# A change to a kernel

A Trainium2 kernel in raw Bass. Each change is traced through the code before it is run; then its result is given, and at the end why.

## The inputs

From the reference program:

~~~python
kernel_name = 'mk_xattn_ffn_d1_seqx_r2_6bf6b0'
~~~

The reference program's inputs, by name, type and shape:

~~~text
x: float32 [32, 512, 512]
ctx_1024: float32 [32, 512, 512]
L0_ffn_W_exp: float32 [512, 2048]
L0_ffn_b_exp: float32 [2048]
L0_ffn_up_weights: float32 [11, 1024, 2, 2]
L0_ffn_up_bias: float32 [2048]
L0_ffn_down_weights: float32 [11, 1024, 2, 2]
L0_ffn_W_con: float32 [2048, 512]
L0_ffn_b_con: float32 [512]
L0_ffn_down_bias: float32 [512]
~~~

## The kernel

This version passes the check below. Parts that the changes do not touch are left out, as marked.

~~~python
import concourse.bass as bass
from concourse import mybir
from contextlib import ExitStack
def xattn_ffn_program(nc, x_in, ctx_in, w_exp, b_exp, up_w, up_bias, down_w, w_con, b_con, down_bias, out):
    f32 = mybir.dt.float32
    f32r = mybir.dt.float32r
    i32 = mybir.dt.int32
    ALU = mybir.AluOpType
    ACT = mybir.ActivationFunctionType
    P = 128
    B, S, D = x_in.shape
    H = w_exp.shape[1]
    KD = D // P
    KH = H // P
    LOW = 7
    HIGH = up_w.shape[0] - LOW
    PAIRS = KH // 2
    E = P // KH
    R = P // E
    G = 4
    Q = 32
    J = 4
    T = B * S // (J * P)
    STEPS_PER_BATCH = S // (Q * J)
    DECAY = 0.9
    EPS = 1e-5
    U = T // 2
# ... lines 28 to 31 left out
    NX = 16
# ... lines 33 to 46 left out
    def token_rows(a):
        return a.rearrange("b s d -> (b s) d").rearrange("(g t j i) d -> g t i j d", g=G, t=T, j=J, i=Q)
    x_rows, ctx_rows, out_rows = token_rows(x_in), token_rows(ctx_in), token_rows(out)
    w1_dram = nc.dram_tensor("w1_products", (PER, P, 4 * P), f32, kind="Internal").ap()
    up_dram = nc.dram_tensor("up_low_folded", (KH, P, D), f32, kind="Internal").ap()
    w2_dram = nc.dram_tensor("w2_split", (NP, P, 2, 2, D), f32, kind="Internal").ap()
    es = ExitStack()
    with es:
        def sb(name, shape, dt=f32, stack=es):
            return stack.enter_context(nc.sbuf_tensor(name, shape, dt))
        def sem(name):
            return es.enter_context(nc.semaphore(name))
        fold = ExitStack()
        wexp = sb("wexp", [P, KD, H], stack=fold)
        WT = sb("WT", [P, KH, D], stack=fold)
        wcon = sb("wcon", [P, KH, D], stack=fold)
        Z = sb("Z", [P, KH, D], stack=fold)
        HX = sb("HX", [P, 2, R, P], stack=fold)
        LX = sb("LX", [P, 2, KH, P], stack=fold)
        half = sb("half", [P, KH * P // 2], stack=fold)
        sel = sb("sel", [P, HIGH + 2, 2, P], stack=fold)
        fold.close()
        over = ExitStack()
        W1f = sb("W1f", [P, KH, KD, P], stack=over)
        sb("gap_wt", [P, 32 * P], stack=over)
        csrc_a = sb("csrc_a", [P, 32 * P], f32r, stack=over)
        csrc_b = sb("csrc_b", [P, 32 * P], f32r, stack=over)
        sb("gap_wcon", [P, 80 * P], stack=over)
        parts_up = sb("parts_up", [P, 8 * P], f32r, stack=over)
        sb("gap_hx", [P, 60 * P], stack=over)
        sel_parts = sb("sel_parts", [P, 2, 2, P], f32r, stack=over)
        top_sel = sb("top_sel", [P, 4, 2, P], f32r, stack=over)
        stmp = sb("stmp", [P, 2, 4, 2 * P], stack=over)
        over.close()
        sums = ExitStack()
        sb("gap_next_x", [P, 304 * P], stack=sums)
        w2x = sb("w2x", [P, 4, 2, D], f32r, stack=sums)
        sums.close()
        folded = ExitStack()
        low_folded = sb("low_folded", [P, KH, D], stack=folded)
        folded.close()
        early = ExitStack()
        w2s = sb("w2s", [P, KH, D], f32r, stack=early)
        early.close()
        ghi = sb("ghi", [P, 2, 4, J * P], f32r)
        glo = sb("glo", [P, 2, 4, J * P], f32r)
        raw = sb("raw", [P, 2, KD, J * P])
        w1r = sb("w1r", [P, RING, 2, 2 * P], f32r)
        w2r = sb("w2r", [P, 2, 2, 2, D], f32r)
        g32 = sb("g32", [P, 4, J * P])
        st = sb("st", [P, 3, J * P])
        sb("gap_steady", [P, D])
        xop = sb("xop", [P, NM, 2, 2, J * P], f32r)
        xs1 = sb("x1", [P, 2 * J, D])
        neg_ident = sb("neg_ident", [P, P], f32r)
        sb("gap_sel", [P, D - P])
        xs = [sb("x0", [P, 2 * J, D]), xs1]
        kv = sb("kv", [P, J, D])
        kvT = sb("kvT", [P, D // Q, Q])
        decay = sb("decay", [P, D])
        bias_row = sb("bias_row", [P, D])
        ident = sb("ident", [P, P])
        scr = sb("scr", [P, 8 * P])
        carry = sb("carry", [P, D // Q])
        keep = sb("keep", [P, T + 1], i32)
# ... lines 112 to 124 left out
        same_e = scr[:, 128:128 + E]
# ... lines 126 to 131 left out
        bias_tmp = kvT[:, :, :].rearrange("p b i -> p (b i)")
        gelu_even = scr[:, 576:576 + KH]
        rank_matrix = scr[:, 768:768 + P]
        def rank_major(a):
            return a.rearrange("p (e r) -> p r e", e=E)
        def flat(a):
            return a.rearrange("p a b -> p (a b)")
        low_src = [flat(Z[:, 0:8, :]), flat(wcon[:, 8:16, :])]
        low_parts = [csrc_a[:, :], csrc_b[:, :]]
        low_rows = [a.rearrange("k (s n) -> k s n", s=2)
                    for a in (Z[0:KH, 8, 0:4 * P], flat(LX[:, 1, 0:4, :])[0:KH])]
        low_lanes = [flat(a)[0:KH, 0:6 * P].rearrange("k (n m) -> k n m", m=P)
                     for a in (Z[:, 14:16, :], wcon[:, 0:2, :])]
        top_src = [flat(Z[:, 10:12, :]), flat(WT[:, 8:10, :])]
        top_parts = [parts_up[:, :], csrc_a[:, 8 * P:16 * P]]
        top_choice = flat(HX[:, 0, 0:8, :]).rearrange("p (o b m) -> p o b m", o=4, b=2)
        part_choice = flat(HX[:, 0, 8:12, :]).rearrange("p (s b m) -> p s b m", s=2, b=2)
# ... lines 149 to 157 left out
        bias_loaded = sem("bias_loaded")
        wexp_loaded = [sem(f"wexp_loaded{c}") for c in range(4)]
# ... lines 160 to 165 left out
        ident_ready = sem("ident_ready")
        sel_zero = sem("sel_zero")
        sel_ready = sem("sel_ready")
        const_ready = sem("const_ready")
        const_base = sem("const_base")
        neg_ready = sem("neg_ready")
        mask_ready = sem("mask_ready")
        sel_rounded = sem("sel_rounded")
        parts_zeroed = [sem("parts_up_zeroed"), sem("parts_dn_zeroed")]
# ... lines 175 to 178 left out
        low_matrix_ready = sem("low_matrix_ready")
# ... lines 180 to 189 left out
        fold_made = sem("fold_made")
# ... lines 191 to 199 left out
        top_zeroed = sem("top_zeroed")
        top_sel_ready = sem("top_sel_ready")
        sel_padded = sem("sel_padded")
        lanes_ready = sem("lanes_ready")
        up_stored = sem("up_stored")
# ... lines 205 to 215 left out
        carry_saved = sem("carry_saved")
# ... lines 217 to 243 left out
        def moved_by(u):
            return u * (MOVES * NX)
        def turned_by(t, j):
            return (t - 2) * J + j
        def wait(eng, semaphore, value):
            if isinstance(value, int) and value <= 0:
                return
            eng.wait_ge(semaphore, value)
        block = es.enter_context(nc.Block())
        def supers(eng, body):
# ... lines 254 to 261 stand in the diff
        FOLD += [("tokens", i, "act") for i in range(2)]
        FOLD += [("high_dn", r, "act") for r in range(R - 3, R)]
        FOLD += [("tokens", i, "act") for i in range(2, J)]
        FOLD += [("turn_low", q, "act") for q in range(KH // 4)]
        FOLD += [("back", k, "act") for k in range(10)]
        FOLD += [("tokens", i, "act") for i in range(J, J + 2)]
        FOLD += [("back", k, "act") for k in range(10, KH)]
        FOLD += [("tokens", i, "act") for i in range(J + 2, 2 * J)]
        FOLD += [("low_dn", k, "split" if k % 2 else "act") for k in range(KH)]
        kept_count, kept_so_far = [], {"act": 0, "dve": 0}
        for _, _, who in FOLD:
# ... lines 273 to 275 left out
        def wait_kept(eng, kind, i):
            who, count = kept_count[fold_at(kind, i)]
            eng.wait_ge(fold_kept[who], count)
        def fold_at(kind, i):
            return [(a, b) for a, b, _ in FOLD].index((kind, i))
# ... lines 281 to 285 left out
        LOWS = LOW - 1
        WHOLE = range(2)
        PARTED = range(LOWS - 2, LOWS)
        PARTS = len(PARTED) + 1
        PLAIN = range(len(WHOLE), PARTED[0])
        def low_part(dn, stage, lane):
            rows, off, n = src_place(stage)
            return low_parts[dn][lane:lane + rows, off:off + n].rearrange("q (b x) -> q b x", b=2)
# ... lines 294 to 296 left out
        def parts_zero(dn):
            first, last = src_place(PARTED[0])[1], sum(src_place(PARTED[-1])[1:])
            return low_parts[dn][:, first:last].bitcast(f32)
        def spreads(dn, stage):
            return dn * (LOWS + HIGH) + stage + 1
        SPREAD_ORDER = (list(range(LOWS + HIGH)), [*range(PARTED[0]), *range(LOWS, LOWS + HIGH), *PARTED])
        def spread_count(dn, stage):
            return dn * (LOWS + HIGH) + SPREAD_ORDER[dn].index(stage) + 1
        UP_DONE = LOWS + HIGH
        ALL_DONE = 2 * UP_DONE
        def path_stage(eng, cur, prev, coef, stage):
            lanes, outer = coef.shape[0], coef.shape[1]
            return eng.tensor_tensor(out=cur.rearrange("p (o a l) -> p o a l", o=outer, a=2),
                                     in0=prev.rearrange("p (o l) -> p o l", o=outer).unsqueeze(2)
                                     .to_broadcast([lanes, outer, 2, 1 << stage]), in1=coef, op=ALU.mult)
        def top_part(dn, lane):
            return top_parts[dn][lane:lane + 4].rearrange("q (b x) -> q b x", b=2)
        def top_whole(dn):
            return top_src[dn][0:4].rearrange("q (x b) -> q b x", b=2)
        TOP_PLACE = ((4, 0, 1, 2), (0, 1, 2, 3))
        TOPS = len(TOP_PLACE[0])
        TOP_FREED = (None, PARTED[0] - 1, PARTED[0], LOWS - 1)
        def w1_columns(w, r):
            return w[:, :, :, r * E:(r + 1) * E].rearrange("p k c e -> p c k e")
        Zd = Z[:, :, :].rearrange("p a b -> p (a b)").rearrange("p (c h) -> p c h", c=KD)
        def kept(kind, i, bank):
            whole = bank[:, :]
            if kind == "WT":
                return WT[:, i, :], whole
            if kind == "low_up":
                return low_folded[:, i, :], whole
            if kind == "high_up":
                return w1_columns(W1f, i), whole.rearrange("p (c k e) -> p c k e", c=KD, e=E)
            if kind == "turn_high":
                return HX[:, 1, 4 * i:4 * i + 4, :].rearrange("p a b -> p (a b)"), whole
            if kind == "high_dn":
                return Zd[:, :, :].rearrange("p c (k r e) -> p c k r e", k=KH, r=R)[:, :, :, i, :],\
                    whole.rearrange("p (c k e) -> p c k e", c=KD, e=E)
            if kind == "turn_low":
                return LX[:, 1, 4 * i:4 * i + 4, :].rearrange("p a b -> p (a b)"), whole
            if kind == "tokens":
                return raw[:, i // J, :, :].rearrange("p c (g j i) -> p c g j i", g=G, j=J)[:, :, :, i % J, :],\
                    whole.rearrange("p (c g i) -> p c g i", c=KD, g=G)
            assert kind == "back"
            return wcon[:, i, :], whole
# ... lines 342 to 351 left out
        def w2_space_free(eng, i):
            slot, use = W2_USE[i]
            if use:
                eng.wait_ge(w2_stored[slot], use * NX)
            elif slot in W2_W1F:
                eng.wait_ge(w1_lo, NG * (W2_W1F[slot] % NP + 1))
            elif slot == W2_APART:
                eng.wait_ge(w1_lo, NG)
            elif slot == 5:
                eng.wait_ge(w1_lo, NG * (NP - 1))
            elif slot == 12:
                eng.wait_ge(w1_lo, NG * NP)
        def wait_w2_stored(eng, k):
            slot, use = W2_USE[W2_ORDER.index(k)]
            eng.wait_ge(w2_stored[slot], (use + 1) * NX)
# ... lines 367 to 378 left out
                return W1f[:, p, :, :].rearrange("p (m c) n -> p m (c n)", m=2)
            if g == 1:
                return W1f[:, p + NP, 2:4, :].rearrange("p (m c) n -> p m (c n)", m=1)
            return stmp[:, n % 2, :, :]
        def ctx_rows_of(h):
            return raw[:, 1, :, :] if h else kv[:, :, :]
        def x_source(m):
            h, c = ((0, 0), (0, 2), (0, 0), (0, 0), (1, 0), (1, 2), (0, 2))[m]
            return raw[:, h, c:c + 2, :]
        def by_token(a):
# ... lines 389 to 398 stand in the diff
                  .then_inc(low_loaded[dn], NX)
        LOW_LOADS = 1 + LOWS - len(WHOLE)
        def load_top(eng, weights, dn):
            eng.dma_start(top_src[dn][0:4], weights[LOW - 1].rearrange("(o n) a b -> o (n a b)", o=4))\
               .then_inc(top_loaded[dn], NX)
        def load_high(eng, weights, dn):
            for b in range(HIGH):
                rows, off, n = src_place(b)
                top = KH >> (b + 1)
                src = weights[LOW + b].rearrange("(i l e n) x y -> i e l (n x y)", i=top, e=E, n=R)
                dst = high_src[dn][0:rows, off:off + n].rearrange("q (l n) -> q l n", l=1 << b)
                for i in range(top):
                    eng.dma_start(dst[i * E:(i + 1) * E], src[i]).then_inc(high_loaded[dn], NX)
        def store_last_row(eng, j, groups):
            end = U - 1
            eng.wait_ge(yb_out, end * (NP * J) + ((NP - 1) * J + j + 1))
            eng.dma_start(out_rows[groups, end * 2 + 1, :, j, :],
                          xs[end % 2][Q * groups.start:Q * groups.stop, J + j, :]).then_inc(out_stored, NX)
        turned_out = kv[:, :, :].rearrange("p j d -> p (j d)").rearrange("p (c q n) -> p c q n", q=G, n=P)
        def move_xT(eng, h, q, moved):
            for g in range(G):
                eng.dma_start(raw[Q * q:Q * q + Q, h, :, g * P:(g + 1) * P],
                              turned_out[Q * g:Q * g + Q, :, q, :]).then_inc(moved, NX)
        @block.sync
        def _(sp):
            def load_tokens(dst, h, rows, t, loaded):
                for j in range(J):
                    sp.dma_start(dst[:, J * h + j, :], rows[:, t, :, j, :]).then_inc(loaded, NX)
            wexp_src = w_exp.rearrange("(c p) h -> p c h", p=P)
# ... lines 428 to 433 stand in the diff
            load_high(sp, up_w, 0)
            load_tokens(xs[0], 0, x_rows, 0, x_loaded[0])
            load_tokens(xs[0], 1, x_rows, 1, x_loaded[1])
            for k in range(KH):
                who, count = kept_count[fold_at("low_up", k)]
                sp.wait_ge(fold_kept[who], count)
                sp.dma_start(up_dram[k], low_folded[:, k, :]).then_inc(up_stored, NX)
            load_top(sp, down_w, 1)
            up_src = up_dram.rearrange("k (e r) d -> (k e) (r d)", e=E)
            sp.wait_ge(up_stored, KH * NX)
            for q in range(4):
                cols = slice(q * R * D // 4, (q + 1) * R * D // 4)
                sp.dma_start(flat(Z[:, :, :])[:, cols], up_src[:, cols]).then_inc(z_loaded[q], NX)
            load_tokens(raw[:, 1, :, :], 0, ctx_rows, 1, ctx_loaded[1])
            wcon_src = w_con.rearrange("(k e r) d -> (k e) (r d)", e=E, r=R)
            sp.wait_ge(coef_spread, spread_count(1, LOWS - 1))
            for part in range(2):
                cols = slice(part * R * D // 2, (part + 1) * R * D // 2)
                sp.dma_start(flat(wcon[:, :, :])[:, cols], wcon_src[:, cols]).then_inc(wcon_loaded[part], NX)
            def load_w1(n, slot):
# ... lines 454 to 551 left out
                        sp.wait_ge(d_done, u * (NP * 2 * J) + p * (2 * J))
                        load_w2((p + 1) % NP, first)
            supers(sp, body)
            end = U - 1
            for j in range(J):
                store_last_row(sp, j, slice(0, G // 2))
            sp.wait_ge(out_stored, end * (2 * J * NX) + 2 * J * NX)
            sp.wait_ge(last_stored, J * NX)
        @block.gpsimd
        def _(pool):
            nc.gpsimd.memset(ident[:, :], 0.0).then_inc(ident_zero, 1)
# ... lines 563 to 569 stand in the diff
                    v = a[0:rows, bit, :].rearrange("q (a b) -> q a b", b=1 << stage)
                    nc.gpsimd.affine_select(out=v, in_=v, compare_op=ALU.not_equal, fill=1.0, base=bit,
                                            pattern=[[-1, P >> stage], [0, 1 << stage]], channel_multiplier=2)\
                        .then_inc(sel_ready, 1)
            def choose_high(b):
                top = KH >> (b + 1)
                for bit in range(2):
                    v = sel[0:E * top, b, bit, :].rearrange("q (i t l e) -> q i t l e", t=2, l=1 << b, e=E)[:, :, bit]
                    nc.gpsimd.affine_select(out=v, in_=v, compare_op=ALU.not_equal, fill=1.0, base=0,
                                            pattern=[[-E, top], [0, 1 << b], [-1, E]], channel_multiplier=1)\
# ... lines 580 to 586 stand in the diff
            for bit in range(2):
# ... lines 588 to 597 stand in the diff
            nc.gpsimd.memset(neg_half[:, :], -0.5).then_inc(neg_ready, 1)
            nc.gpsimd.memset(eps[:, :], EPS).then_inc(neg_ready, 1)
            pool.wait_ge(bias_loaded, 4 * NX)
            nc.gpsimd.tensor_tensor(out=bias_row[:, :], in0=bias_row[:, :], in1=bias_tmp, op=ALU.add)\
                .then_inc(bias_row_ready, 1)
            pool.wait_ge(fold_made, fold_at("low_up", KH - 1) + 1)
            nc.gpsimd.memset(top_parts[1].bitcast(f32), 0.0).then_inc(top_zeroed, 1)
            def high_matrix(dn):
                pool.wait_ge(path_product, ALL_DONE if dn else UP_DONE)
                pool.wait_ge(mask_ready, 1)
                if dn:
                    pool.wait_ge(coef_spread, ALL_DONE)
                nc.gpsimd.tensor_tensor(
                    out=HX[:, dn, :, :].rearrange("p r (k e) -> p r k e", e=E),
                    in0=high_full.rearrange("p (r k) -> p r k", r=R).unsqueeze(3).to_broadcast([P, R, KH, E]),
                    in1=same_e.unsqueeze(1).unsqueeze(1).to_broadcast([P, R, KH, E]), op=ALU.mult)\
# ... lines 614 to 628 left out
            def add_bias(t, h, x, js=range(J)):
                for j in js:
                    pool.wait_ge(xn_ready, t * J + (j + 1))
                    nc.gpsimd.tensor_tensor(out=x[:, J * h + j, :], in0=x[:, J * h + j, :], in1=bias_row[:, :],
# ... lines 633 to 653 left out
            pool.wait_ge(low_matrix_ready, 2)
# ... lines 655 to 691 left out
            def body(u, x):
                for h in range(2):
                    rstd_rows(u * 2 + h)
                    rstd_gated(u * 2 + h)
                    add_bias(u * 2 + h, h, x)
            for u in range(1, U):
                body(u, xs[u % 2])
            end = U - 1
            pool.wait_ge(ya_out, U * J)
            for j in range(J):
# ... lines 702 to 708 stand in the diff
            def fold_step(kind, i):
                n = fold_at(kind, i)
                bank = ps_f[n % 3]
                if kind == "low_dn":
                    act.wait_ge(fold_made, n + 1)
                    w2_space_free(act, i)
                    act.activation(w2_slot(i)[:, 0, :], bank[:, :], ACT.Copy).then_inc(hi_split, 1)
                    if i % 2:
                        act.wait_ge(hi_taken, i // 2 + 1)
                        act.activation(w2_slot(i - 1)[:, 1, :], ps_f[(n - 1) % 3][:, :], ACT.Copy)\
                           .then_inc(fold_kept["act"], 1)
                elif FOLD[n][2] == "act":
                    act.wait_ge(fold_made, n + 1)
                    act.activation(*kept(kind, i, bank), ACT.Copy).then_inc(fold_kept["act"], 1)
            def square(u, h):
                act.wait_ge(ctx_loaded[h], (u + 1) * (J * NX))
                act.activation(ctx_rows_of(h), ctx_rows_of(h), ACT.Square).then_inc(squared, 1)
            def coefs_hi(dn, stage):
                act.wait_ge(low_loaded[dn], LOW_LOADS * NX)
                act.wait_ge(parts_zeroed[dn], 1)
                act.activation(low_part(dn, stage, 0), low_whole(dn, stage), ACT.Copy).then_inc(coef_hi, 1)
            def weights_hi(n, groups=range(NG)):
# ... lines 731 to 735 left out
                for g in groups:
# ... lines 737 to 740 left out
                    act.activation(w1_stage(n, g)[:, :, 0, :], w1_group(n, g), ACT.Copy).then_inc(w1_hi, 1)
            def tokens_hi(u, m, first):
# ... lines 743 to 750 left out
                    if first:
                        wait_kept(act, "tokens", 2 * J - 1)
                    else:
                        act.wait_ge(xT_moved[1], moved_by(u))
                else:
                    act.wait_ge(xsum_ready, u * 4 + {3: 1, 4: 2, 2: 3, 6: 4}[m])
                act.activation(xop[:, XPOS[m], 0, :, :], x_source(m), ACT.Copy).then_inc(xhi_ready, 1)
            def top_hi(dn):
                act.wait_ge(top_loaded[dn], NX)
                act.wait_ge(top_zeroed, dn + 1)
# ... lines 761 to 780 stand in the diff
            act.wait_ge(path_product, UP_DONE)
            act.wait_ge(mask_ready, 1)
            for e in range(E):
                last = act.activation(HX[:, 0, :, :].rearrange("p r (k e) -> p r k e", e=E)[:, :, :, e],
                                      high_full.rearrange("p (r k) -> p r k", r=R), ACT.Copy, scale=same_e[:, e:e + 1])
            last.then_inc(high_matrix_ready, 1)
            for r in range(R):
                fold_step("high_up", r)
                if r == 6:
                    square(0, 1)
                    act.wait_ge(coef_spread, ALL_DONE)
                    act.activation(neg_ident[:, :], ident[:, :], ACT.Copy, scale=-1.0).then_inc(neg_ident_ready, 1)
                if r == 13:
                    act.wait_ge(bcol_turned, 1)
                    act.activation(bcol, ps[4][:, 256:256 + 2 * KH], ACT.Copy).then_inc(bcol_kept, 1)
# ... lines 796 to 800 left out
            act.activation(yb, ps[4][:, 256:256 + KH], ACT.Copy).then_inc(yb_kept, 1)
            act.wait_ge(high_matrix_ready, 2)
            act.activation(rank_matrix.rearrange("p (r e) -> p r e", e=E), rank_major(ident[:, :]), ACT.Copy)\
# ... lines 804 to 850 left out
            def body(u, par, first, last):
                def copy(p, i, bank, m):
                    act.wait_ge(m_done, u * PER + (p * NM + m + 1))
                    act.activation(st[:, i, :], bank[:, :], ACT.Copy).then_inc(copied, 1)
# ... lines 855 to 864 left out
                def round_g(p, q, n):
# ... lines 866 to 868 left out
                    act.activation(ghi[:, p % 2, q, :], g32[:, q, :], ACT.Copy).then_inc(ghi_ready, 1)
                for p in range(NP):
# ... lines 871 to 875 left out
                    if first and p == 2:
                        square(u + 1, 1)
# ... lines 878 to 885 left out
                    if first and p == 0:
# ... lines 887 to 895 left out
                        act.activation(gelu_bias[:, :], ps_yb[:, 0:KH], ACT.Copy).then_inc(gelu_bias_ready, 1)
# ... lines 897 to 906 left out
                    if first and p == 1:
                        square(u + 1, 0)
# ... lines 909 to 914 left out
                    if p == 0 and not first and not last:
                        square(u + 1, 0)
                    if p == 1 and not first and not last:
                        square(u + 1, 1)
# ... lines 919 to 925 left out
                    else:
                        gelu_direct(p, 3, p + NP)
                        gelu_summed(p, 2, p)
                        round_g(p, 2, 4)
                        round_g(p, 3, 4)
                    if ahead:
                        tokens_hi(u + 1, 5, False)
            supers(act, body)
            for j in range(J):
                store_last_row(act, j, slice(G // 2, G))
# ... lines 936 to 953 stand in the diff
                    order = "p (l a o) -> p o a l"
                if not first and stage >= PARTED[0]:
                    order = "p (o l a) -> p o a l"
                return a.rearrange(order, o=outer, a=2, l=1 << stage)
            def path_products(dn, first, stages, places, full, spare, outer):
                prev = None
                for stage in range(stages):
                    n = outer << (stage + 1)
                    cur = (full if (stages - 1 - stage) % 2 == 0 else spare)[:, 0:n]
                    bank, col = places[stage]
                    dve.wait_ge(coef_spread, spread_count(dn, first + max(stage, PARTED[0] - 1)))
# ... lines 965 to 977 left out
            def lane_rows(dn):
                dve.wait_ge(low_loaded[dn], LOW_LOADS * NX)
                for stage in WHOLE:
# ... lines 981 to 985 left out
            def coefs_lo(dn, stages=PARTED):
                for stage in stages:
                    i = stage - PARTED[0]
                    dve.wait_ge(coef_hi, dn * PARTS + i + 1)
                    nc.vector.tensor_tensor(out=low_part(dn, stage, Q), in0=low_whole(dn, stage),
                                            in1=low_part(dn, stage, 0).bitcast(f32), op=ALU.subtract)\
                        .then_inc(coef_lo, 1)
            def top_lo(dn):
                dve.wait_ge(coef_hi, dn * PARTS + PARTS)
                nc.vector.tensor_tensor(out=top_part(dn, Q), in0=top_whole(dn), in1=top_part(dn, 0).bitcast(f32),
                                        op=ALU.subtract).then_inc(coef_lo, 1)
            def low_products(dn):
                if dn:
                    dve.wait_ge(low_matrix_ready, 1)
                path_products(dn, 0, LOWS, LOW_PLACE, half[:, :], flat(LX[:, dn, :, :]), KH)
            def top_products(dn):
                dve.wait_ge(path_product, spreads(dn, LOWS - 1))
                for c, bank in enumerate(TOP_PLACE[dn]):
                    dve.wait_ge(top_spread, dn * TOPS + c + 1)
                    whole, paths = LX[:, dn, 4 * c:4 * c + 4, :], half[:, 2 * c * P:2 * (c + 1) * P]
                    coef = spread_view(ps[bank][:, :], 0, LOW - 1, KH // 4)
                    if dn:
                        last = nc.vector.tensor_tensor(
                            out=whole.rearrange("p o (r a e) -> p o a e r", r=R, a=2),
                            in0=paths.rearrange("p (o e r) -> p o e r", o=KH // 4, r=R).unsqueeze(2)
                            .to_broadcast([P, KH // 4, 2, E // 2, R]),
                            in1=coef.rearrange("p o a (e r) -> p o a e r", r=R), op=ALU.mult)
                    else:
                        last = path_stage(nc.vector, flat(whole), paths, coef, LOW - 1)
                last.then_inc(low_matrix_ready, 1)
            def high_products(dn):
                if dn:
                    dve.wait_ge(high_matrix_ready, 1)
                path_products(dn, LOWS, HIGH, HIGH_PLACE, high_full, high_half, R)
            def fold_step(kind, i):
                n = fold_at(kind, i)
                bank = ps_f[n % 3]
                if kind == "low_dn":
                    if i % 2 == 0:
                        return
                    dve.wait_ge(hi_split, i + 1)
                    nc.vector.tensor_tensor(out=w2_slot(i)[:, 1, :], in0=bank[:, :], in1=w2_slot(i)[:, 0, :].bitcast(f32),
                                            op=ALU.subtract).then_inc(fold_kept["dve"], 1)
                elif FOLD[n][2] == "dve":
                    dve.wait_ge(fold_made, n + 1)
                    nc.vector.tensor_copy(*kept(kind, i, bank)).then_inc(fold_kept["dve"], 1)
# ... lines 1032 to 1036 left out
            turned = kv[:, :, :].rearrange("p j d -> p (j d)").rearrange("p (b j i) -> p b j i", j=J, i=Q)
            def scan_chunk(t, h, j):
# ... lines 1039 to 1048 left out
                dve.wait_ge(carry_saved, n + 1)
                nc.vector.scalar_tensor_tensor(out=kvT[:, :, 0], in0=carry[:, :], scalar=DECAY, in1=kvT[:, :, 0],
# ... lines 1051 to 1053 left out
                nc.vector.tensor_tensor_scan(out=flat, data0=decay[:, :], data1=flat, initial=0.0,
                                             op0=ALU.mult, op1=ALU.add).then_inc(scanned, 1)
                dve.wait_ge(scanned, n + 1)
                if j < J - 1:
                    nc.vector.tensor_copy(carry[:, :], kvT[:, :, Q - 1]).then_inc(carry_saved, 1)
                else:
                    nc.vector.tensor_scalar(carry[:, :].bitcast(i32), kvT[:, :, Q - 1].bitcast(i32),
                                            keep[:, bass.ds(t, 1)], None, ALU.bitwise_and).then_inc(carry_saved, 1)
# ... lines 1062 to 1123 left out
            def token_sum(u, i, first=False):
                r11, r12 = raw[:, 0, 0:2, :], raw[:, 1, 0:2, :]
                r21, r22 = raw[:, 0, 2:4, :], raw[:, 1, 2:4, :]
                if i == 0:
                    if first:
                        wait_kept(dve, "tokens", 2 * J - 1)
                    else:
                        dve.wait_ge(xT_moved[1], moved_by(u))
                    dve.wait_ge(xlo_ready, u * NM + 1)
                if i in (1, 2, 3):
                    dve.wait_ge(xsum_ready, u * 4 + i)
                if i == 2:
# ... lines 1136 to 1152 stand in the diff
            lane_rows(1)
            coefs_lo(1)
            dve.wait_ge(const_ready, 2)
            dve.wait_ge(bias_row_ready, 1)
            for j in range(J):
                scan_chunk(0, 0, j)
            stats1(0, 0, xs[0], range(J))
            high_products(0)
            dve.wait_ge(mean1_ready, J)
            stats1(0, 1, xs[0], range(J), means=False)
# ... lines 1163 to 1370 left out
        def _(pe):
            pe.wait_ge(ident_ready, 1)
            def spread(dn):
# ... lines 1374 to 1381 left out
                def whole_spread(place, stage):
                    bank, col = place
                    n = 2 << stage
                    for i in range(n):
                        at = col + i * KH
                        last = nc.tensor.matmul(ps[bank][:, at:at + KH], low_lanes[dn][:, n - 2 + i, :], ident[0:KH, 0:KH],
                                                start=True, stop=True)
                    last.then_inc(coef_spread, 1)
                def parted_spread(place, stage):
                    rows, off, n = src_place(stage)
                    bank = place[0]
                    for c in range(n // 1024):
                        for bit in range(2):
                            at = off + bit * (n // 2) + c * 512
                            last = nc.tensor.matmul(ps[bank + c][:, :], sel_parts[:, stage - PARTED[0], bit, :],
# ... lines 1397 to 1399 left out
                def top(cs):
                    pe.wait_ge(top_sel_ready, 4)
                    pe.wait_ge(coef_lo, dn * PARTS + PARTS)
                    for c in cs:
                        if dn:
                            pe.wait_ge(path_product, spreads(dn, LOWS - 1))
                        elif TOP_FREED[c] is not None:
                            pe.wait_ge(path_product, spreads(dn, TOP_FREED[c]))
                        for bit in range(2):
                            last = nc.tensor.matmul(ps[TOP_PLACE[dn][c]][:, :], top_sel[:, c, bit, :],
                                                    top_parts[dn][:, bit * 512:(bit + 1) * 512],
                                                    start=(bit == 0), stop=(bit == 1))
                        last.then_inc(top_spread, 1)
                def low(stages):
                    pe.wait_ge(low_loaded[dn], LOW_LOADS * NX)
                    for stage in stages:
                        if dn:
                            pe.wait_ge(path_product, max(stage, 3) + 1)
                        if stage in WHOLE:
                            pe.wait_ge(lanes_ready, 3 * dn + 2 * stage + 1)
                            whole_spread(LOW_PLACE[stage], stage)
                        elif stage in PARTED:
                            i = stage - PARTED[0]
                            pe.wait_ge(sel_rounded, 2)
                            pe.wait_ge(coef_lo, dn * PARTS + i + 1)
                            parted_spread(LOW_PLACE[stage], stage)
                        else:
                            pe.wait_ge(sel_ready, 2 * (LOWS - stage))
                            stage_spread(low_src[dn], LOW_PLACE[stage], stage, HIGH + stage - PLAIN[0], "q (o l a b) -> q o a l b")
                def high(stages):
                    pe.wait_ge(high_loaded[dn], HIGH_LOADS * NX)
                    pe.wait_ge(sel_ready, 2 * (len(PARTED) + len(PLAIN) + HIGH))
                    if dn:
                        pe.wait_ge(path_product, UP_DONE)
                    for b in stages:
                        stage_spread(high_src[dn], HIGH_PLACE[b], b, b, "q (l o a b) -> q o a l b")
                return low, high, top
            def fold_step(kind, i):
                n = fold_at(kind, i)
                bank = ps_f[n % 3]
                if n >= 3:
                    who, count = kept_count[n - 3]
                    pe.wait_ge(fold_kept[who], count)
                if kind == "low_up":
                    nc.tensor.matmul(bank[:, :], LX[:, 0, i, :], WT[:, i, :], start=True, stop=True)\
                        .then_inc(fold_made, 1)
                    return
                if kind == "low_dn":
                    k = W2_ORDER[i]
                    wait_kept(pe, "back", k)
                    nc.tensor.matmul(bank[:, :], LX[:, 1, k, :], wcon[:, k, :], start=True, stop=True)\
                        .then_inc(fold_made, 1)
                    if i % 2:
                        pe.wait_ge(neg_ident_ready, 1)
                        pe.wait_ge(hi_split, i)
                        nc.tensor.matmul(ps_f[(n - 1) % 3][:, :], neg_ident[:, :], w2_slot(i - 1)[:, 0, :],
                                         start=False, stop=True, skip_group_check=True).then_inc(hi_taken, 1)
                    return
                if kind == "tokens":
                    pe.wait_ge(xn_ready, i + 1)
                for c in range(4):
                    o = bank[:, c * P:(c + 1) * P]
                    block_c = slice(c * P, (c + 1) * P)
                    if kind == "WT":
                        last = nc.tensor.transpose(o, wexp[:, c, i * P:(i + 1) * P], ident[:, :])
                    elif kind == "high_up":
                        last = nc.tensor.matmul(o, Z[:, i, block_c], HX[:, 0, i, :], start=True, stop=True)
                    elif kind == "turn_high":
                        last = nc.tensor.transpose(o, HX[:, 1, 4 * i + c, :], ident[:, :])
                    elif kind == "high_dn":
                        last = nc.tensor.matmul(o, wcon[:, i, block_c], HX[:, 1, i, :], start=True, stop=True)
                    elif kind == "turn_low":
                        last = nc.tensor.matmul(o, LX[:, 1, 4 * i + c, :], rank_major(ident[:, :]), start=True, stop=True)
                    elif kind == "tokens":
                        last = nc.tensor.transpose(o, kv[:, i % J, block_c], ident[:, :])
                    elif kind == "back":
                        last = nc.tensor.transpose(o, Zd[:, c, i * P:(i + 1) * P], ident[:, :])
# ... lines 1477 to 1495 stand in the diff
            spread_low_dn(range(PARTED[0]))
            spread_high_dn(range(HIGH))
            pe.wait_ge(high_matrix_ready, 1)
            for r in range(R):
                if r % 4 == 0:
                    pe.wait_ge(z_loaded[r // 4], NX)
                fold_step("high_up", r)
                if r == 3:
                    spread_low_dn(PARTED)
                if r == 9:
                    spread_top_dn((0, 1, 2, 3))
                if r == 11:
                    pe.wait_ge(path_product, ALL_DONE)
                    pe.wait_ge(bias_loaded, 4 * NX)
                    nc.tensor.transpose(ps[4][:, 256:256 + 2 * KH], bias_rows, ident[0:2 * KH, 0:2 * KH])\
# ... lines 1511 to 1528 left out
            pe.wait_ge(low_matrix_ready, 2)
# ... lines 1530 to 1683 left out
~~~

## The check

Each version is built for the chip and then run in the instruction-level simulator with its race detector on. The run must end, and the outputs must be finite and agree with the reference within bounds. A version can fail by a data race, a semaphore race, a deadlock, NaN or inf, wrong values, a read of memory that it has not written, or a refusal by the build. The simulator fills memory that was never written with NaN and refuses most reads of bytes that still belong to an earlier tile. The race detector takes semaphore waits and drains, with what follows from them, as order. Queue order serves between TensorE's matmuls and transposes, except in the row-tile case below; on another engine it does not order a compute instruction's write after an earlier compute instruction's read, whatever the distance. It also counts as data races, when nothing orders them, two engines on one PSUM bank and 32-partition quadrant, reads included; two matmuls from different row tiles of one tiling mode into one bank and quadrant; and two Pool instructions in which different Q7 cores both read or both write the same 16 partitions, the cores being counted from each operand's start partition. A wait on an engine's compute instruction covers its earlier compute instructions. Most reads of SBUF or PSUM bytes last written under another tensor's name are refused, padding included.

## Change 1, to the kernel above

~~~diff
--- before.py
+++ after.py
@@ -254,8 +254,10 @@
             body(0, 0, first=True, last=False)
             for u in range(1, U):
                 body(u, u % 2, first=False, last=(u == U - 1))
-        FOLD = [("WT", k, "dve" if k in (1, 3) else "act") for k in range(KH)]
-        FOLD += [("low_up", k, "act") for k in range(KH)]
+        FOLD = [("WT", k, "act") for k in range(12)]
+        FOLD += [("low_up", k, "act") for k in range(KH // 2)]
+        FOLD += [("WT", k, "act") for k in range(12, KH)]
+        FOLD += [("low_up", k, "act") for k in range(KH // 2, KH)]
         FOLD += [("high_up", r, "act") for r in range(R)]
         FOLD += [("turn_high", q, "act") for q in range(R // 4)]
         FOLD += [("high_dn", r, "act") for r in range(R - 3)]
@@ -389,10 +391,11 @@
             return a.rearrange("p (g j i) -> p g j i", g=G, i=Q)
         def by_chunk(a):
             return a.rearrange("p (j g i) -> p g j i", g=G, i=Q)
-        def load_coefs(eng, weights, dn):
+        def load_lanes(eng, weights, dn):
             eng.dma_start(low_rows[dn], weights[0:len(WHOLE)].rearrange("s (k n) a b -> k s (n a b)", k=KH))\
                .then_inc(low_loaded[dn], NX)
-            for stage in range(len(WHOLE), LOWS):
+        def load_stages(eng, weights, dn, stages):
+            for stage in stages:
                 rows, off, n = src_place(stage)
                 src = weights[stage].rearrange("(k q l) a b -> q k (l a b)", k=KH, q=rows)
                 eng.dma_start(low_src[dn][0:rows, off:off + n].rearrange("q (k n) -> q k n", k=KH), src)\
@@ -428,6 +431,7 @@
             def load_wexp(q):
                 part = slice(q * H // 4, (q + 1) * H // 4)
                 sp.dma_start(wexp[:, :, part], wexp_src[:, :, part]).then_inc(wexp_loaded[q], NX)
+            load_stages(sp, up_w, 0, reversed(PARTED))
             for q in range(4):
                 load_wexp(q)
             load_tokens(kv, 0, ctx_rows, 0, ctx_loaded[0])
@@ -563,7 +567,7 @@
             pool.wait_ge(ident_zero, 1)
             nc.gpsimd.affine_select(out=ident[:, :], in_=ident[:, :], compare_op=ALU.not_equal, fill=1.0, base=0,
                                     pattern=[[-1, P]], channel_multiplier=1).then_inc(ident_ready, 1)
-            pool.wait_ge(sel_zero, 1)
+            nc.gpsimd.memset(parts_zero(1), 0.0).then_inc(parts_zeroed[1], 1)
             def choose(a, stage):
                 rows = (P // 2) >> stage
                 for bit in range(2):
@@ -580,7 +584,7 @@
                         .then_inc(sel_ready, 1)
             nc.gpsimd.memset(sel_parts[:, :, :, :].bitcast(f32), 0.0).then_inc(sel_padded, 1)
             nc.gpsimd.memset(top_sel[:, :, :, :].bitcast(f32), 0.0).then_inc(sel_padded, 1)
-            pool.wait_ge(sel_zero, 2)
+            pool.wait_ge(sel_zero, 1)
             for stage in reversed(PARTED):
                 choose(part_choice[:, stage - PARTED[0]], stage)
             v = top_choice[0:Q].rearrange("q o b (h m) -> q o b h m", h=2)
@@ -588,10 +592,11 @@
                 nc.gpsimd.affine_select(out=v[:, :, bit, bit, :], in_=v[:, :, bit, bit, :], compare_op=ALU.not_equal,
                                         fill=1.0, base=0, pattern=[[-1, 4], [0, P // 2]], channel_multiplier=1)\
                     .then_inc(top_sel_ready, 1)
+            pool.wait_ge(sel_zero, 2)
             for stage in reversed(PLAIN):
                 choose(sel[:, HIGH + stage - PLAIN[0]], stage)
-            load_coefs(pool, down_w, 1)
-            nc.gpsimd.memset(parts_zero(1), 0.0).then_inc(parts_zeroed[1], 1)
+            load_lanes(pool, down_w, 1)
+            load_stages(pool, down_w, 1, range(len(WHOLE), LOWS))
             load_high(pool, down_w, 1)
             for b in range(HIGH):
                 choose_high(b)
@@ -702,7 +707,8 @@
                 pool.dma_start(out_rows[:, end * 2, :, j, :], xs[end % 2][:, j, :]).then_inc(last_stored, NX)
         @block.scalar
         def _(act):
-            load_coefs(act, up_w, 0)
+            load_lanes(act, up_w, 0)
+            load_stages(act, up_w, 0, PLAIN)
             load_top(act, up_w, 0)
             act.dma_start(bias_rows[0:KH, :], b_exp.rearrange("(k p) -> k p", p=P)).then_inc(bias_loaded, NX)
             act.dma_start(bias_rows[KH:2 * KH, :], up_bias.rearrange("(k p) -> k p", p=P)).then_inc(bias_loaded, NX)
@@ -761,20 +767,33 @@
                 act.activation(top_part(dn, 0), top_whole(dn), ACT.Copy).then_inc(coef_hi, 1)
             act.wait_ge(ident_ready, 1)
             act.activation(scr[:, 1016:1024], ident[:, 0:8], ACT.Gelu)
-            for k in range(KH):
-                if k == KH // 2:
-                    for stage in PARTED:
-                        coefs_hi(0, stage)
-                    top_hi(0)
-                    act.dma_start(bias_row[:, :], b_con.partition_broadcast(P)).then_inc(bias_loaded, NX)
-                    act.dma_start(bias_tmp, down_bias.partition_broadcast(P)).then_inc(bias_loaded, NX)
-                    for stage in PARTED:
-                        coefs_hi(1, stage)
+            for stage in PARTED:
+                coefs_hi(0, stage)
+            act.wait_ge(sel_padded, 2)
+            act.wait_ge(sel_ready, 2 * len(PARTED))
+            for lane in (0, Q):
+                act.activation(sel_parts[lane:lane + Q], part_choice[0:Q], ACT.Copy).then_inc(sel_rounded, 1)
+            act.dma_start(bias_row[:, :], b_con.partition_broadcast(P)).then_inc(bias_loaded, NX)
+            act.dma_start(bias_tmp, down_bias.partition_broadcast(P)).then_inc(bias_loaded, NX)
+            fold_step("WT", 0)
+            top_hi(0)
+            fold_step("WT", 1)
+            act.wait_ge(top_sel_ready, 2)
+            for lane in (0, Q):
+                act.activation(top_sel[lane:lane + Q], top_choice[0:Q], ACT.Copy).then_inc(top_sel_ready, 1)
+            for k in range(2, 10):
                 fold_step("WT", k)
-            for k in range(KH):
+            for stage in PARTED:
+                coefs_hi(1, stage)
+            for k in range(10, 12):
+                fold_step("WT", k)
+            for k in range(KH // 2):
                 fold_step("low_up", k)
-                if k == 1:
-                    square(0, 0)
+            for k in range(12, KH):
+                fold_step("WT", k)
+            square(0, 0)
+            for k in range(KH // 2, KH):
+                fold_step("low_up", k)
             top_hi(1)
             act.dma_start(hc_up, up_w[LOW:LOW + HIGH].rearrange("s (m p) a b -> p s m (a b)", p=P))\
                .then_inc(coef_loaded, NX)
@@ -936,18 +955,8 @@
         @block.vector
         def _(dve):
             nc.vector.memset(HX[0:Q, 0, 0:12, :], 0.0).then_inc(sel_zero, 1)
+            nc.vector.memset(parts_zero(0), 0.0).then_inc(parts_zeroed[0], 1)
             nc.vector.memset(sel[:, :, :, :], 0.0).then_inc(sel_zero, 1)
-            nc.vector.memset(decay[:, :], DECAY).then_inc(const_base, 1)
-            nc.vector.memset(keep[:, :], -1).then_inc(const_base, 1)
-            nc.vector.memset(carry[:, :], 0.0).then_inc(carry_saved, 1)
-            nc.vector.memset(parts_zero(0), 0.0).then_inc(parts_zeroed[0], 1)
-            nc.vector.memset(top_parts[0].bitcast(f32), 0.0).then_inc(top_zeroed, 1)
-            dve.wait_ge(const_base, 2)
-            nc.vector.memset(decay[:, :].rearrange("p (b i) -> p b i", i=Q)[:, :, 0:1], 0.0).then_inc(const_ready, 1)
-            nc.vector.memset(keep[:, STEPS_PER_BATCH - 1:T:STEPS_PER_BATCH], 0).then_inc(const_ready, 1)
-            dve.wait_ge(ident_ready, 1)
-            nc.vector.reduce_sum(same_e, ident[:, :].rearrange("p (k e) -> p e k", e=E), axis=mybir.AxisListType.X)\
-                .then_inc(mask_ready, 1)
             def spread_view(a, first, stage, outer):
                 order = "p (o a l) -> p o a l"
                 if not first and stage in WHOLE:
@@ -1136,17 +1145,18 @@
                     dve.wait_ge(xlo_ready, u * NM + (XPOS[3] + 1))
                 out, a, b = ((r11, r12, r11), (r12, r22, r12), (r11, r22, r11), (r21, r21, r11))[i]
                 nc.vector.tensor_tensor(out=out, in0=a, in1=b, op=ALU.subtract).then_inc(xsum_ready, 1)
-            for k in range(KH // 4):
-                fold_step("WT", k)
-            dve.wait_ge(sel_padded, 2)
-            dve.wait_ge(sel_ready, 2 * len(PARTED))
-            nc.vector.tensor_copy(sel_parts[0:Q], part_choice[0:Q]).then_inc(sel_rounded, 1)
             lane_rows(0)
-            nc.vector.tensor_copy(sel_parts[Q:2 * Q], part_choice[0:Q]).then_inc(sel_rounded, 1)
+            nc.vector.memset(top_parts[0].bitcast(f32), 0.0).then_inc(top_zeroed, 1)
             coefs_lo(0)
-            dve.wait_ge(top_sel_ready, 2)
-            for lane in (0, Q):
-                nc.vector.tensor_copy(top_sel[lane:lane + Q], top_choice[0:Q]).then_inc(top_sel_ready, 1)
+            nc.vector.memset(decay[:, :], DECAY).then_inc(const_base, 1)
+            nc.vector.memset(keep[:, :], -1).then_inc(const_base, 1)
+            nc.vector.memset(carry[:, :], 0.0).then_inc(carry_saved, 1)
+            dve.wait_ge(const_base, 2)
+            nc.vector.memset(decay[:, :].rearrange("p (b i) -> p b i", i=Q)[:, :, 0:1], 0.0).then_inc(const_ready, 1)
+            nc.vector.memset(keep[:, STEPS_PER_BATCH - 1:T:STEPS_PER_BATCH], 0).then_inc(const_ready, 1)
+            dve.wait_ge(ident_ready, 1)
+            nc.vector.reduce_sum(same_e, ident[:, :].rearrange("p (k e) -> p e k", e=E), axis=mybir.AxisListType.X)\
+                .then_inc(mask_ready, 1)
             top_lo(0)
             low_products(0)
             top_products(0)
@@ -1477,19 +1487,27 @@
                 last.then_inc(fold_made, 1)
             spread_low, spread_high, spread_top = spread(0)
             spread_low_dn, spread_high_dn, spread_top_dn = spread(1)
+            spread_low(WHOLE)
+            for k in range(12):
+                if k % 4 == 0:
+                    pe.wait_ge(wexp_loaded[k // 4], NX)
+                if k == 2:
+                    spread_low(PLAIN)
+                if k == 4:
+                    spread_low(PARTED)
+                if k == 6:
+                    spread_top((0, 1))
+                if k == 8:
+                    spread_top((2,))
+                if k == 10:
+                    spread_top((3,))
+                fold_step("WT", k)
+            pe.wait_ge(low_matrix_ready, 1)
             for k in range(KH):
                 if k == KH // 2:
-                    spread_low(range(LOWS))
-                if k % 4 == 0:
-                    pe.wait_ge(wexp_loaded[k // 4], NX)
-                if k == 3 * KH // 4:
-                    spread_top((0, 1))
-                if k == 3 * KH // 4 + 2:
-                    spread_top((2,))
-                fold_step("WT", k)
-            spread_top((3,))
-            pe.wait_ge(low_matrix_ready, 1)
-            for k in range(KH):
+                    pe.wait_ge(wexp_loaded[3], NX)
+                    for i in range(12, KH):
+                        fold_step("WT", i)
                 wait_kept(pe, "WT", k)
                 fold_step("low_up", k)
             spread_high(range(HIGH))
~~~

### Trace

1. The diff in order:
- FOLD: all WT steps go to act. The order is WT 0-11, low_up 0-7, WT 12-15, low_up 8-15. It touches `ps_f`, `fold_made`, `fold_kept`, `WT`, `low_folded` and `wexp`.
- `load_coefs` splits into `load_lanes` and `load_stages` (`low_loaded`).
- sync: the PARTED stages of up_w are loaded ahead of wexp.
- gpsimd: `parts_zero(1)` moves early, the `sel_zero` waits move, and the down loads follow.
- scalar, head: `load_lanes` plus PLAIN.
- scalar, body: the sel_parts and top_sel copies arrive from DVE, and WT/low_up are interleaved.
- vector, head: `decay`, `keep`, `carry`, `same_e` and the top_parts zero move later.
- vector, later: the WT steps and the sel copies are removed.
- tensor: the spreads move among WT 0-11, WT 12-15 run inside the low_up loop, and the wait on `wexp_loaded[3]` moves there.

2. Constants. `for c in range(4)` with 128-column blocks fills a 512-wide bank, so D=512 and KD=4. Four wexp quarters of four k each give KH=16 and H=2048, hence E=8 and R=16. LOWS=6, WHOLE=0,1, PLAIN=2,3, PARTED=4,5, PARTS=3.

3. `low_loaded[0]`: lanes 1, PLAIN 2 and PARTED 2 make 5. `LOW_LOADS = 1 + LOWS - len(WHOLE)` is 5. The waits ask for the full 5*NX, so two issuing queues do no harm. `low_loaded[1]` is 1+4=5. The count closes.

4. Fold order. PE runs WT 0-11, low_up 0-7, then at `k == KH // 2` WT 12-15, then low_up 8-15. Act runs WT 0, 1, 2-9, 10-11, low_up 0-7, WT 12-15, low_up 8-15. Both match FOLD. n is 0-11, 12-19, 20-23, 24-31. low_up 15 is still n=31, so gpsimd's wait of 32 before the `top_parts[1]` memset is unchanged. No count disagrees.

5. Addresses in units of P fp32 elements, from the stacked allocations. fold: wexp 0-64, WT 64-128, wcon 128-192, Z 192-256, HX 256-288, LX 288-320, half 320-328, sel 328-340. over: W1f 0-64, gap to 96, csrc_a 96-128, csrc_b 128-160, gap to 240, parts_up 240-248, gap to 308, sel_parts 308-312, top_sel 312-320. `low_folded` is allocated after `sums.close()` and is the first tensor of its own stack, [P, 16, 512], so it lies at 0-64, over wexp.

6. Does a WT copy destroy low_parts[0], which is csrc_a over WT 8-15? `spread_low(PARTED)` is issued at PE k=4. WT 8 and above are copied only after `fold_made`, which comes from later PE instructions. The Trainium skill says matmuls complete in program order, so this closes.

7. Early `parts_zero(1)`: it writes columns of csrc_b within 128-160, in wcon's region. The printed wcon loads come after `coef_spread`, and `lane_rows(1)` and `coefs_hi(1)` come later, the latter behind `parts_zeroed[1]`. Nothing printed conflicts.

8. Deadlock between act and DVE? Act's `coefs_hi(0)` needs `parts_zeroed[0]` (DVE's second memset) and the loads. sel_parts needs `sel_padded` 2 and `sel_ready` 4, which gpsimd supplies, the latter after `sel_zero` 1. `top_hi(0)` needs `top_zeroed` 1, set by DVE after `lane_rows(0)`, which is shown waiting on the loads; its remaining lines are left out. PE `spread_top((0, 1))` at k=6 needs `coef_lo` 3, so DVE `top_lo(0)`, which waits `coef_hi` 3 from `top_hi(0)`, issued by act before WT 1. It also needs `top_sel_ready` 4: two from gpsimd and two from act before WT 2. All are reached. No cycle in the printed lines.

9. Now the moved WT 12-15. PE reads `wexp[:, c, i * P:(i + 1) * P]`, at address 16c+i. For i=12..15 that is 12-16, 28-32, 44-48 and 60-64. Does low_up 0-7 touch these? Its act copy writes `low_folded[:, i, :]` at 4i to 4i+4. low_up 0 is 0-4, low_up 3 is 12-16, low_up 7 is 28-32. So low_up 3 covers the c=0 blocks of WT 12-15, and low_up 7 the c=1 blocks, before those transposes are issued.

10. The order at low_up 3 (n=15). The third quarter, `wexp[:, :, part]` for q=3, is columns 1536-2047 of each chunk, so that DMA also writes 12-16. Its completion is `wexp_loaded[3]`. Act copies low_up 3 after `act.wait_ge(fold_made, n + 1)`, 16. PE up to n=15 has waited only `wexp_loaded[0]`, `[1]` and `[2]`, through `pe.wait_ge(wexp_loaded[k // 4], NX)` at k=0, 4, 8. The new `pe.wait_ge(wexp_loaded[3], NX)` stands at k=8, after low_up 7. Could another chain carry it? `low_matrix_ready` comes from coefficient loads, sel masks and spreads. `low_loaded[0]` covers DMAs issued earlier on sync, and the Trainium skill's DMA page says completion is not FIFO per issuing engine. No printed chain includes quarter 3. Two writes to bytes 12-16 of each partition, one by DMA and one by ScalarE, are therefore unordered.

11. A second unordered pair. WT 12 (n=20) waits for the keeping of n=17, low_up 5. Its c=1 transpose reads 28-29, while act's low_up 7 copy (n=19) waits only `fold_made` 20, which precedes WT 12. PE read and ScalarE write have no order.

12. Beyond order, low_up 3's copy is ordered before WT 12 (n=17 kept covers n=15). So WT 12's c=0 read of 12-13 finds bytes last written as `low_folded`, unless the late DMA overwrote them. That is wrong W_exp data. It comes after step 10's access.

13. Before the change every WT transpose, and the wait on all four quarters, preceded low_up 0 on PE. So low_folded's overlay on wexp was ordered through `fold_made`. The interleave removes exactly that.

14. The remaining moves: `decay`, `keep` and `carry` are written in DVE order ahead of `scan_chunk`, whose shown waits include `const_ready` and `carry_saved`. `same_e` still signals `mask_ready`, awaited by act and gpsimd. Nothing there fails earlier.

15. Ranking: the earliest fault is low_up 3's write against the quarter-3 wexp DMA, unordered whatever the timing. The low_up 7/WT 12 race and WT 12's read of bytes now named low_folded follow. The forecast is a data race, with wrong W_exp data as the nearest alternative.

Verdict before the run: it fails with a data race (chance of passing: 3 in 100).

### Result

The version failed with a data race.

~~~text
RaceCondition: Single-core race (core 0)
WRITE(low_folded) without proper synchronization with prior op WRITE(wexp) that updates wexp_loaded3 to 16, but this WRITE only waited on wexp_loaded3 >= 0. The prior op is SDMA packets on HWDGE queue of SP (qSPDynamicHW) engines 0,1,2,3,4,5,6,7,8,9,10,11,12,13,14,15 (#5 on engine 0).
Prior Instruction I-57 :  SP DMACopy out=[dt.float32@wexp_set+1536:[[8192, 128], [2048, 4], [1, 512]]] in=[dt.float32@in_L0_ffn_W_exp_dram_set+1536:[[2048, 128], [262144, 4], [1, 512]]] queue=qSPDynamicHW mode=Copy oob_is_err=True cce_op=AluOpType.bypass single_packet=False ant_dge_precooked=True  update:S[wexp_loaded3]+=16
Current Instruction I-4404 : ACT Activation wait:S[fold_made]>=16 out=[dt.float32@low_folded_set+1536:[[8192, 128], [1, 512]]] in=[dt.float32@ps5_set:[[512, 128], [1, 512]], 0, 1, 0] func=ActivationFunctionType.Copy  update:S[fold_kept_act]++1
~~~

## Trying a fix

Step 10 found it: I-4404 with `fold_made` >= 16 is low_up 3's copy, and I-57 is the quarter-3 load behind `wexp_loaded3`; both begin at element 1536. Storing low_up 0-7 outside quarter 3 also cures steps 11 and 12 and keeps the interleave.

~~~diff
--- before.py
+++ after.py
@@ -322,4 +322,5 @@
             return w[:, :, :, r * E:(r + 1) * E].rearrange("p k c e -> p c k e")
         Zd = Z[:, :, :].rearrange("p a b -> p (a b)").rearrange("p (c h) -> p c h", c=KD)
+        FOLDED_AT = [s for s in range(KH) if s % 4 < 3] + [s for s in range(KH) if s % 4 == 3]
         def kept(kind, i, bank):
             whole = bank[:, :]
@@ -327,5 +328,5 @@
                 return WT[:, i, :], whole
             if kind == "low_up":
-                return low_folded[:, i, :], whole
+                return low_folded[:, FOLDED_AT[i], :], whole
             if kind == "high_up":
                 return w1_columns(W1f, i), whole.rearrange("p (c k e) -> p c k e", c=KD, e=E)
@@ -442,5 +443,5 @@
                 who, count = kept_count[fold_at("low_up", k)]
                 sp.wait_ge(fold_kept[who], count)
-                sp.dma_start(up_dram[k], low_folded[:, k, :]).then_inc(up_stored, NX)
+                sp.dma_start(up_dram[k], low_folded[:, FOLDED_AT[k], :]).then_inc(up_stored, NX)
             load_top(sp, down_w, 1)
             up_src = up_dram.rearrange("k (e r) d -> (k e) (r d)", e=E)
~~~

Slot s lies in wexp quarter s % 4. low_up 0-7 now fill slots 0, 1, 2, 4, 5, 6, 8 and 9, whose loads and transposes precede their `fold_made`. Slots 3, 7, 11 and 15 come at low_up 12-15, after WT 15. The store uses the same permutation, so `up_dram` keeps its order and no count or space changes. The risk is a left-out reader of `low_folded` or a second fault hidden by this one. Chance of passing: 83 in 100.

The patched version passed the check.

The run confirms that moving the slots suffices; the patched version was not run on a chip. The patch cures the fault: the copies of low_up 0-7 no longer touch quarter 3, and the copies that do wait for `fold_made` counts that PE reaches only after WT 15. It adds no wait and no space, and gives up nothing of the interleave. The forecast's risk of a left-out reader did not show. The slot order and the matching store were tested only together.

## Why change 1 failed

The rule, from the check's text and the message: a write needs an order after an earlier write to its bytes by a DMA or another engine, and semaphore waits and drains, with what follows from them, give that order. Before the change that order came through `fold_made`, since PE waited for all four quarters before low_up 0.

A chip can be harmed too (not run). The low_up 3 copy is ordered before WT 12, so if the DMA lands first, WT 12 to 15 transpose folded data. If it lands last, it may destroy low_up 3 before the store.

The trace in hindsight. The forecast was right, and step 10 decided it. Steps 5, 11 and 12 recount correctly, and so do the addresses of step 9. Its closing "before those transposes are issued" is false for low_up 7 against WT 12 and 13, which wait only for the keeping of low_up 5 and 6; step 11 rightly finds no order there. Step 10's "bytes 12-16" are units of step 5, that is elements 1536 to 2047, and its "third quarter" is q=3, the fourth load. Step 14 is false in a detail: "`scan_chunk`, whose shown waits include `const_ready`"; the `dve.wait_ge(const_ready, 2)` stands before the loop that calls it, while `carry_saved` is waited inside. The result settles step 10's doubt whether another chain carries quarter 3. Steps 8 and 10 spoke only for printed lines. The second faults, low_up 7 against WT 12 and WT 12's read of overwritten bytes, are absent from the patched version, since low_up 0-7 no longer write quarter 3.

To carry over. When steps that read a buffer are moved behind steps that write its overlay, map both in the same units and check, for each early write, that the loads and reads of those exact bytes are ordered before it.
